# Software-pipelining of the attention loop: layer norm and residual update delayed by one batch, staging two batches ahead, value splitting moved to VectorE, expert accumulators and final store rearranged

A Trainium2 kernel in raw Bass, reviewed for correctness before it was run.

## The reference

~~~python
import numpy as np
import jax
import jax.numpy as jnp
def _softmax(x, axis=-1):
    return jax.nn.softmax(x, axis=axis)
def _gelu(x):
    return jax.nn.gelu(x, approximate=True)
def _silu(x):
    return jax.nn.silu(x)
def _sigmoid(x):
    return jax.nn.sigmoid(x)
def _layernorm(x, axis=-1, eps=1e-05):
    m = jnp.mean(x, axis=axis, keepdims=True)
    v = jnp.var(x, axis=axis, keepdims=True)
    return (x - m) / jnp.sqrt(v + eps)
def _scatter_add(tgt, idx, src, axis=0):
    return tgt.at[idx].add(src)
def _segment_sum(src, seg, n):
    return jax.ops.segment_sum(src, seg, n)
kernel_name = 'mk_prb_d1_jaxref_r8_417d11'
def setup_inputs(seed: int=0):
    np.random.seed(seed)
    _w = jnp.asarray
    def _L0_attn_setup():
        import jax, jax.numpy as jnp
        import numpy as np
        D_MODEL = 128
        H = 8
        S = 128
        HD = 128
        LV = 12
        B = 2
        T = 256
        def _level_structure(t, num_levels):
            idx = np.arange(t)
            d = idx[:, None] - idx[None, :]
            lvl = np.where(d <= 0, 0, np.floor(np.log2(np.maximum(d, 1))).astype(np.int64) + 1)
            lvl = np.minimum(lvl, num_levels - 1)
            mask = d >= 0
            return (jnp.asarray(lvl), jnp.asarray(mask))
        key = jax.random.key(seed)
        ks = jax.random.split(key, 8)
        sd = 1.0 / np.sqrt(D_MODEL)
        return {'x': jax.random.normal(ks[0], (B, T, D_MODEL), jnp.float32), 'Wq': jax.random.normal(ks[1], (H * S, D_MODEL), jnp.float32) * sd, 'Wk': jax.random.normal(ks[2], (H * S, D_MODEL), jnp.float32) * sd, 'Wv': jax.random.normal(ks[3], (H * HD, D_MODEL), jnp.float32) * sd, 'Wg': jax.random.normal(ks[4], (H, D_MODEL), jnp.float32) * sd, 'bg': jnp.zeros((H,), jnp.float32), 'Wdl': jax.random.normal(ks[5], (H * LV, D_MODEL), jnp.float32) * sd, 'Lparam': jnp.ones((H, LV), jnp.float32), 'Wo': jax.random.normal(ks[6], (D_MODEL, H * HD), jnp.float32) / np.sqrt(H * HD), 'ln_g': jnp.ones((D_MODEL,), jnp.float32), 'ln_b': jnp.zeros((D_MODEL,), jnp.float32)}
    _L0_attn_in = _L0_attn_setup()
    def _L0_ffn_setup():
        import jax, jax.numpy as jnp
        import numpy as np
        B, T, D, F, E = (2, 128, 128, 512, 8)
        EPS = 1e-06
        key = jax.random.key(seed)
        k = jax.random.split(key, 5)
        scale = 0.02
        return {'x': jax.random.normal(k[0], (B, T, D), dtype=jnp.float32), 'rms_w': jnp.ones((D,), dtype=jnp.float32), 'gate_w': jax.random.normal(k[1], (E, D), dtype=jnp.float32) * scale, 'W1': jax.random.normal(k[2], (E, D, F), dtype=jnp.float32) * scale, 'b1': jnp.zeros((E, F), dtype=jnp.float32), 'W2': jax.random.normal(k[3], (E, F, D), dtype=jnp.float32) * scale, 'b2': jnp.zeros((E, D), dtype=jnp.float32)}
    _L0_ffn_in = _L0_ffn_setup()
    _d = {'L0_attn_x': _L0_attn_in['x'], 'L0_attn_Wq': _L0_attn_in['Wq'], 'L0_attn_Wk': _L0_attn_in['Wk'], 'L0_attn_Wv': _L0_attn_in['Wv'], 'L0_attn_Wg': _L0_attn_in['Wg'], 'L0_attn_bg': _L0_attn_in['bg'], 'L0_attn_Wdl': _L0_attn_in['Wdl'], 'L0_attn_Lparam': _L0_attn_in['Lparam'], 'L0_attn_Wo': _L0_attn_in['Wo'], 'L0_attn_ln_g': _L0_attn_in['ln_g'], 'L0_attn_ln_b': _L0_attn_in['ln_b'], 'L0_ffn_rms_w': _L0_ffn_in['rms_w'], 'L0_ffn_gate_w': _L0_ffn_in['gate_w'], 'L0_ffn_W1': _L0_ffn_in['W1'], 'L0_ffn_b1': _L0_ffn_in['b1'], 'L0_ffn_W2': _L0_ffn_in['W2'], 'L0_ffn_b2': _L0_ffn_in['b2']}
    _x0 = _d['L0_attn_x']
    _d['L0_attn_x'] = jax.random.normal(jax.random.fold_in(jax.random.key(seed), 1), (32, 256, 128), dtype=_x0.dtype)
    del _x0
    return _d
def reference(L0_attn_x, L0_attn_Wq, L0_attn_Wk, L0_attn_Wv, L0_attn_Wg, L0_attn_bg, L0_attn_Wdl, L0_attn_Lparam, L0_attn_Wo, L0_attn_ln_g, L0_attn_ln_b, L0_ffn_rms_w, L0_ffn_gate_w, L0_ffn_W1, L0_ffn_b1, L0_ffn_W2, L0_ffn_b2):
    def _L0_attn_ref(x, Wq, Wk, Wv, Wg, bg, Wdl, Lparam, Wo, ln_g, ln_b):
        import jax, jax.numpy as jnp
        import numpy as np
        D_MODEL = 128
        H = 8
        S = 128
        HD = 128
        LV = 12
        B = 2
        T = 256
        def _level_structure(t, num_levels):
            idx = np.arange(t)
            d = idx[:, None] - idx[None, :]
            lvl = np.where(d <= 0, 0, np.floor(np.log2(np.maximum(d, 1))).astype(np.int64) + 1)
            lvl = np.minimum(lvl, num_levels - 1)
            mask = d >= 0
            return (jnp.asarray(lvl), jnp.asarray(mask))
        b, t, _ = x.shape
        q = (x @ Wq.T).reshape(b, t, H, S)
        k = (x @ Wk.T).reshape(b, t, H, S)
        v = (x @ Wv.T).reshape(b, t, H, HD)
        g = -jax.nn.softplus(x @ Wg.T + bg)
        dl = (x @ Wdl.T).reshape(b, t, H, LV)
        lam = jax.nn.softplus(dl + Lparam[None, None])
        G = jnp.cumsum(g, axis=1)
        lvl, mask = _level_structure(t, LV)
        scale = 1.0 / np.sqrt(S)
        scores = jnp.einsum('bthd,bshd->bhts', q, k) * scale
        Gh = G.transpose(0, 2, 1)
        logdecay = Gh[:, :, :, None] - Gh[:, :, None, :]
        logdecay = jnp.where(mask[None, None], logdecay, -jnp.inf)
        decay = jnp.exp(logdecay)
        lvl_oh = jax.nn.one_hot(lvl, LV, dtype=x.dtype)
        lamw = jnp.einsum('bthl,tsl->bhts', lam, lvl_oh)
        A = scores * decay * lamw
        y = jnp.einsum('bhts,bshd->bthd', A, v).reshape(b, t, H * HD)
        out = y @ Wo.T + x
        mu = out.mean(-1, keepdims=True)
        var = out.var(-1, keepdims=True)
        return (out - mu) * jax.lax.rsqrt(var + 1e-05) * ln_g + ln_b
    def _L0_ffn_ref(x, rms_w, gate_w, W1, b1, W2, b2):
        import jax, jax.numpy as jnp
        import numpy as np
        B, T, D, F, E = (2, 128, 128, 512, 8)
        EPS = 1e-06
        ms = jnp.mean(x * x, axis=-1, keepdims=True)
        xn = x * jax.lax.rsqrt(ms + EPS) * rms_w
        logits = jnp.einsum('btd,ed->bte', xn, gate_w)
        scores = jax.nn.softmax(logits, axis=-1)
        top1_idx = jnp.argmax(scores, axis=-1)
        top1_score = jnp.max(scores, axis=-1)
        out = jnp.zeros_like(xn)
        for e in range(E):
            h = jax.nn.silu(jnp.einsum('btd,df->btf', xn, W1[e]) + b1[e])
            ye = jnp.einsum('btf,fd->btd', h, W2[e]) + b2[e]
            out = jnp.where((top1_idx == e)[..., None], ye, out)
        return out * top1_score[..., None]
    x = L0_attn_x
    xn = _layernorm(x, axis=-1)
    x = x + _L0_attn_ref(xn, L0_attn_Wq, L0_attn_Wk, L0_attn_Wv, L0_attn_Wg, L0_attn_bg, L0_attn_Wdl, L0_attn_Lparam, L0_attn_Wo, L0_attn_ln_g, L0_attn_ln_b) + _L0_ffn_ref(xn, L0_ffn_rms_w, L0_ffn_gate_w, L0_ffn_W1, L0_ffn_b1, L0_ffn_W2, L0_ffn_b2)
    return x
_drawn_inputs = setup_inputs
def setup_inputs(seed=0):
    import zlib
    import numpy as np
    out = dict(_drawn_inputs(seed))
    spreads = {'L0_attn_bg': (0.0, 0.8),
     'L0_attn_Lparam': (1.0, 0.6),
     'L0_attn_ln_g': (1.0, 0.2),
     'L0_attn_ln_b': (0.0, 0.317),
     'L0_ffn_rms_w': (1.0, 0.6),
     'L0_ffn_b1': (0.0, 0.8),
     'L0_ffn_b2': (0.0, 0.8)}
    factors = {'L0_ffn_gate_w': 5.25, 'L0_ffn_W1': 8.0, 'L0_ffn_W2': 8.0}
    for name, (base, spread) in spreads.items():
        noise = np.random.default_rng([zlib.crc32(name.encode()), seed]).standard_normal(out[name].shape)
        drawn = base * np.exp(spread * noise) if base else spread * noise
        out[name] = jnp.asarray(drawn.astype(out[name].dtype))
    for name, factor in factors.items():
        out[name] = (out[name] * factor).astype(out[name].dtype)
    return out
~~~

## The kernel before

This version passed the check below.

Parts that the change does not touch are left out, as marked.

~~~python
from contextlib import ExitStack
import concourse.bass as bass
import numpy as np
from concourse import mybir
ALU = mybir.AluOpType
ACT = mybir.ActivationFunctionType
F32 = mybir.dt.float32
BF16 = mybir.dt.bfloat16
U16 = mybir.dt.uint16
AX_X = mybir.AxisListType.X
P = 128
NB, T, D = 32, 256, 128
H = 8
LV = 9
TW = 4
NP3 = 3
HG = 4
VR = NP3 * TW * LV
CR = NP3 * HG * LV
KR = VR + TW
LW = T - TW + P
NT = NB * T // P
E, F = 8, 512
FT = F // P
BIG = -1.0e30
LAM_MIN = 2.0 ** -63
UNITS = [(0, 0), (0, 1), (1, 1)]
ROUNDS = 16
R_T, R_DL, R_GATE, R_Z, R_U, R_GT, R_V = 0, 1, 2, 3, 7, 11, 12
HALF = NB // 2
XW = D + 4
C_RMS, C_SCORE = D, D + 1
ST = NT + E
GRP = 4
NG = NT // GRP
NS = 4
def bf16_bits(a):
    return (np.ascontiguousarray(a, np.float32).view(np.uint32) >> 16).astype(np.uint16)
def level_constants():
# ... lines 40 to 61 left out
    return {
        "c_level": bf16_bits(m), "c_own": own, "c_causal": bf16_bits(causal.reshape(TW, H * T)),
        "c_before": bf16_bits(np.triu(np.ones((P, P), np.float32), 1)), "c_all": bf16_bits(np.ones((P, P), np.float32)),
        "c_eid": np.tile(np.arange(E, dtype=np.float32), (P, 1)), "c_kP": np.tile(P * np.arange(NT, dtype=np.float32), (P, 1)),
        "c_tile": np.tile(np.arange(ST, dtype=np.float32), (P, 1)),
# ... lines 67 to 69 left out
def build(nc, a, out):
    ctx = ExitStack()
    with ctx:
        def sb(name, shape, dt=F32):
            return ctx.enter_context(nc.sbuf_tensor(name, shape, dt))
        def psum(name, shape):
            return ctx.enter_context(nc.psum_tensor(name, shape, F32))
        def sem(name):
            return ctx.enter_context(nc.semaphore(name))
# ... lines 79 to 128 left out
        u = sb("u", [P, 2, 2, H * D])
        val = sb("val", [KR, 2, H, T], BF16)
        negG = sb("negG", [P, 2, 4, HG])
        zz = sb("zz", [CR, 4, T])
        na = sb("na", [CR, 4, T])
        ones = sb("ones", [CR, T])
        gsum = sb("gsum", [CR, 2, T])
        lnlam = sb("lnlam", [CR, 2, T])
        v32 = sb("v32", [CR, 2, T])
        r32 = sb("r32", [CR, 2, T])
        vb = sb("vb", [CR, 2, T], BF16)
        vparts = sb("vparts", [CR, 2, T], BF16)
        expo = sb("expo", [P, 2, H, P])
        att = sb("att", [P, 2, H, P])
        o = sb("o", [P, 2, D])
        ostats = sb("ostats", [P, 2, 6])
        osum = sb("osum", [P, 2, 2])
        odif = sb("odif", [P, 2])
        omean = sb("omean", [P, 2])
# ... lines 148 to 203 left out
        act_misc = sem("act_misc")
        dve_misc = sem("dve_misc")
        zz_done = sem("zz_done")
        na_done = sem("na_done")
        ex_done = sem("ex_done")
        l1_done = sem("l1_done")
        sp_done = sem("sp_done")
        lnlam_done = sem("lnlam_done")
        scan_done = sem("scan_done")
        pool_step = sem("pool_step")
        parts_done = sem("parts_done")
        arg_full = sem("arg_full")
        exp_done = sem("exp_done")
        s_full = sem("s_full")
        mult_done = sem("mult_done")
        av_done = sem("av_done")
        ln_step = sem("ln_step")
        ostat_done = sem("ostat_done")
        olog_done = sem("olog_done")
# ... lines 223 to 264 left out
        XC = NT // 4
        rows_dram = nc.dram_tensor("rows_by_slot", (ST * P, XW), F32, kind="Internal").ap()
        y_dram = nc.dram_tensor("y_by_slot", (ST * P, D), F32, kind="Internal").ap()
# ... lines 268 to 270 left out
        ACT_ROUNDS = [R_T] + [R_Z + k for k in range(4)] + [R_U + k for k in range(4)]
        DVE_ROUNDS = [R_DL, R_GATE, R_GT] + [R_V + k for k in range(4)]
# ... lines 273 to 286 left out
        def _(sp):
            for c in range(4):
                sp.dma_start(x_all[:, c * XC:(c + 1) * XC, :], x_dram[:, c * XC:(c + 1) * XC, :]).then_inc(xload[c], 16)
            for dst, name in ((ident, "c_ident"), (own, "c_own"), (minus, "c_minus"), (zbias, "zbias"), (lng, "lng"), (lnb, "lnb"),
                              (gate, "gate"), (rmsw, "rmsw"), (eid, "c_eid"), (kP, "c_kP"), (tileid, "c_tile"), (prow, "c_prow"), (bias32, "bias")):
                sp.dma_start(dst[:], a[name]).then_inc(loads, 16)
            sp.dma_start(wdl[:].rearrange("p g c -> p (g c)"), a["wdl"]).then_inc(loads, 16)
            sp.dma_start(wg[:].rearrange("p g c -> p (g c)"), a["wg"]).then_inc(loads, 16)
            sp.dma_start(level[:], a["c_level"].bitcast(BF16)).then_inc(loads, 16)
            sp.dma_start(rep[:].rearrange("p h v -> p (h v)"), a["c_rep"].bitcast(BF16)).then_inc(loads, 16)
            for k in range(2):
                sp.dma_start(val[VR:KR, k].rearrange("p h t -> p (h t)"), a["c_causal"].bitcast(BF16)).then_inc(loads, 16)
            for dst, name in ((before, "c_before"), (allones, "c_all")):
                sp.dma_start(dst[:], a[name].bitcast(BF16)).then_inc(loads, 16)
            for k in range(4):
                sp.dma_start(wstage[:, k, :], a["w4"][k]).then_inc(wloads, 16)
            sp.wait_ge(mn_full, 4)
            sp.dma_start(wstage[:].rearrange("p a b -> p (a b)"), a["w1"]).then_inc(w1_loaded, 16)
            sp.dma_start(w2[:].rearrange("p e t d -> p (e t d)"), a["w2"]).then_inc(w1_loaded, 16)
            sp.wait_ge(zero_set, 1)
            sp.dma_start(rows_tiles, rowst[:, 0:1, :].broadcast_to([P, ST, XW])).then_inc(zeroed, 16)
            for q in range(4):
                sp.wait_ge(row_out[q], 16 * HALF)
            sp.wait_ge(av_done, 3 * HALF)
            for q in range(NS):
                sp.dma_start(xs[:, q, :], rows_tiles[:, q, :]).then_inc(xs_in[q], 16)
            for q in range(NS):
                sp.wait_ge(xf_done, q + 1)
                sp.dma_start(xs[:, q, :], rows_tiles[:, NS + q, :]).then_inc(xs_in[q], 16)
            def exchange(k, q, last):
                sp.wait_ge(yx_done, k + 1)
                sp.dma_start(y_tiles[:, bass.ds(k, 1), :], yb[:, q:q + 1, :]).then_inc(y_out[q], 16)
                if not last:
                    sp.wait_ge(xf_done, k + (NS + 1))
                    sp.dma_start(xs[:, q:q + 1, :], rows_tiles[:, bass.ds(k + 2 * NS, 1), :]).then_inc(xs_in[q], 16)
            with sp.Fori(0, ST // NS - 2) as i:
                for q in range(NS):
                    exchange(NS * i + q, q, False)
            for k in range(ST - 2 * NS, ST):
                exchange(k, k % NS, True)
            with sp.Fori(0, HALF) as i:
                sp.wait_ge(got_added, 4 * i + 4)
                sp.dma_start(out_dram[:, bass.ds(4 * i, 4), :], x_all[:, bass.ds(4 * i, 4), :]).then_inc(stored, 16)
            sp.wait_ge(stored, 16 * HALF)
        LOADS = 21 * 16
        @block.tensor
        def _(pe):
            def mn_products():
                pe.wait_ge(wloads, 64)
                for k in range(4):
                    src = 2 * (k // 2)
                    for q in range(4):
                        h = 4 * (k % 2) + q
                        dst = (sc[:, k % 2] if k < 2 else acc[:, k % 2].rearrange("p (h d) -> p h d", d=D))[:, q]
                        mm = nc.tensor.matmul(dst, wstage[:, src, h * D:(h + 1) * D], wstage[:, src + 1, h * D:(h + 1) * D],
                                              start=True, stop=True)
                    mm.then_inc(mn_full, 1)
            def r_turn(b, k, first):
                pe.wait_ge(xnb_done, b * 1 + 1)
                emptied(pe, b, R_T, first)
                for n in range(2):
                    mm = nc.tensor.transpose(misc[:, R_T % 2, n * P:(n + 1) * P], xnb[:, n], ident[:])
                mm.then_inc(misc_full, 1)
            def r_values(b, k, first):
                pe.wait_ge(act_misc, b * len(ACT_ROUNDS) + 1)
                for r, w in ((R_DL, wdl), (R_GATE, wg)):
                    emptied(pe, b, r, first)
                    for g in range(2):
                        mm = nc.tensor.matmul(misc[0:CR, r % 2, g * T:(g + 1) * T], w[:, g, :], xnT[:, k, :], start=True, stop=True)
                    mm.then_inc(misc_full, 1)
            def r_z(b, k, first):
                for r in range(4):
                    emptied(pe, b, R_Z + r, first)
                    for q in range(2):
                        mm = nc.tensor.matmul(misc[:, (R_Z + r) % 2, q * T:(q + 1) * T], m_all[:, 2 * r + q, :], xnT[:, k, :],
                                              start=True, stop=True)
                    mm.then_inc(misc_full, 1)
            def r_u(b, k, first):
                for r in range(4):
# ... lines 366 to 386 left out
            def arguments(b, k, n, first):
# ... lines 388 to 392 left out
                for j in range(P // TW):
                    t = qt * P + j * TW
                    w = T - TW - (t - ks * P)
                    mm = nc.tensor.matmul(arg[:, j // 16, :, (j % 16) * TW:(j % 16 + 1) * TW], level[:, w:w + P],
                                          val[:, k, :, t:t + TW], start=(j % 16 == 0), stop=True, skip_group_check=True)
                mm.then_inc(arg_full, 1)
            def scores(b, k, n, first):
                ks, qt = UNITS[n]
                if n == 0:
                    pe.wait_ge(act_misc, b * len(ACT_ROUNDS) + len(ACT_ROUNDS))
                for half in range(2):
                    if not (first and n == 0):
                        pe.wait_ge(mult_done, 6 * b + (2 * n + half - 1))
                    nc.tensor.matmul(sc[:, half], xnT[:, k, ks * P:(ks + 1) * P], zT[:, k, 4 * half:4 * half + 4, qt * P:(qt + 1) * P],
                                     start=True, stop=True).then_inc(s_full, 1)
            def weigh(b, k, n, first):
                ks, qt = UNITS[n]
                m = (3 * k + n) % 2
                if n == 0 and not first:
                    pe.wait_ge(ln_step, 4 * b - 3)
                for h in range(H):
                    if h % 4 == 0:
                        pe.wait_ge(mult_done, 6 * b + (2 * n + h // 4 + 1))
                    mm = nc.tensor.matmul(acc[:, qt, 0:D], att[:, m, h, :], u[:, k, ks, h * D:(h + 1) * D],
                                          start=(h == 0 and n < 2), stop=(h == H - 1 and n != 1))
                mm.then_inc(av_done, 1)
            def body(b, k, nxt, first=False):
                c, kn = b + 1, 1 - k
                arguments(b, k, 0, first)
                scores(b, k, 0, first)
                if nxt:
                    r_turn(c, kn, False)
                    r_values(c, kn, False)
                arguments(b, k, 1, first)
                scores(b, k, 1, first)
                if nxt:
                    r_z(c, kn, False)
                weigh(b, k, 0, first)
                arguments(b, k, 2, first)
                scores(b, k, 2, first)
                if nxt:
# ... lines 434 to 439 left out
            def router():
                def turn_group(j, k):
                    pe.wait_ge(staged, j + 1)
                    for n in range(GRP):
                        mm = nc.tensor.transpose(arg_bank[k][:, n * P:(n + 1) * P], stage[k][:, n, :], ident[:])
                    mm.then_inc(turned, 1)
                def logit_group(j, k):
                    pe.wait_ge(unturned, j + 1)
                    for n in range(GRP):
                        mm = nc.tensor.matmul(misc[:, 0, bass.ds((j * GRP + n) * E, E)], stageT[k][:, n * P:(n + 1) * P], gate[:],
                                              start=True, stop=True, skip_group_check=True)
                    mm.then_inc(logit_full, 1)
                pe.wait_ge(gate_ready, 1)
                turn_group(0, 0)
# ... lines 454 to 461 left out
            def ranks():
                pe.wait_ge(onehot_done, 1)
                nc.tensor.matmul(arg_bank[0], before[:], onehot, start=True, stop=True)
                nc.tensor.matmul(arg_bank[1], allones[:], onehot, start=True, stop=True).then_inc(rank_full, 1)
            def experts():
                def expert_of(n, k):
                    return nc.tensor.value_load(texpi[0:1, bass.ds(k, 1)], min_val=0, max_val=E - 1)
                def turn_rows(k, q):
                    pe.wait_ge(xf_done, k + 1)
                    nc.tensor.transpose(sc[:, q % 2, 0, :], xf[:, q % 2, :], ident[:]).then_inc(xT_full, 1)
                def hidden(k, q):
                    e = expert_of(0, k)
# ... lines 474 to 476 left out
                    nc.tensor.matmul(arg_bank[q % 2], xfT[:, q % 2, :], w1[:, bass.ds(e, 1), :].rearrange("p a f -> p (a f)"),
                                     start=False, stop=True).then_inc(h_full, 1)
                def turn_hidden(k, q):
                    pe.wait_ge(h_done, k + 1)
                    for t in range(FT):
                        mm = nc.tensor.transpose(misc[:, q % 2, t * P:(t + 1) * P], hb[:, q % 2, t * P:(t + 1) * P], ident[:])
                    mm.then_inc(hT_full, 1)
                def project(k, q):
                    e = expert_of(1, k)
                    pe.wait_ge(hT_done, k + 1)
                    if not (isinstance(k, int) and k < 2):
                        pe.wait_ge(yx_done, k - 1)
                    nc.tensor.matmul(acc[:, q % 2, 0:D], sel[:, q, :], bparts[:, F:F + D], start=True, stop=False)
                    for t in range(FT):
                        mm = nc.tensor.matmul(acc[:, q % 2, 0:D], hT[:, q % 2, t * P:(t + 1) * P],
                                              w2[:, bass.ds(e, 1), t, :].rearrange("p a d -> p (a d)"), start=False, stop=(t == FT - 1))
                    mm.then_inc(yx_full, 1)
                pe.wait_ge(w1_ready, 1)
                pe.wait_ge(w1_loaded, 32)
                pe.wait_ge(act_misc, len(ACT_ROUNDS) * (HALF + 1))
                pe.wait_ge(dve_misc, len(DVE_ROUNDS) * (HALF + 1))
                pe.wait_ge(mult_done, 6 * HALF)
                pe.wait_ge(ln_step, 4 * HALF - 3)
                staggered(((2, turn_rows), (1, hidden), (0, turn_hidden), (-1, project)), pe)
                pe.wait_ge(yx_done, ST)
            mn_products()
            pe.wait_ge(loads, LOADS)
            pe.wait_ge(mn_used, 4)
            router()
            ranks()
            pe.wait_ge(sorted_, 1)
            r_turn(0, 0, True)
# ... lines 509 to 523 left out
        def _(act):
# ... lines 525 to 572 left out
            def softlog(b, k):
                act.wait_ge(na_done, b + 1)
                nc.scalar.activation(na[:], na[:], ACT.Exp).then_inc(ex_done, 1)
                act.wait_ge(ex_done, b + 1)
                nc.scalar.activation(na[:], na[:], ACT.Ln, bias=epsc[0:CR, 1:2]).then_inc(l1_done, 1)
            def loglam(b, k):
                act.wait_ge(sp_done, b + 1)
                nc.scalar.activation(lnlam[:], zz[:, 0:2, :], ACT.Ln, bias=epsc[0:CR, 2:3]).then_inc(lnlam_done, 1)
            def z_out(b, k):
                for r in range(4):
                    evac(b, R_Z + r, zT[:, k, 2 * r:2 * r + 2, :], misc[:, (R_Z + r) % 2, :].rearrange("p (h t) -> p h t", h=2))
            def u_out(b, k):
                for r in range(4):
                    evac(b, R_U + r, u[:, k, r // 2, (r % 2) * 512:(r % 2 + 1) * 512], misc[:, (R_U + r) % 2, :])
            def exps(b, k, n, first):
                ks, qt = UNITS[n]
                m = (3 * k + n) % 2
# ... lines 590 to 592 left out
                for h in range(H):
                    ins = nc.scalar.activation(expo[:, m, h, :].rearrange("p (a c) -> p a c", a=2), arg[:, :, h, :], ACT.Exp,
                                               bias=negG[:, k, 2 * ks + h // HG, h % HG:h % HG + 1])
                ins.then_inc(exp_done, 1)
            def out_rstd(b):
                act.wait_ge(ostat_done, b + 1)
                nc.scalar.activation(orstd[:], odev[:], ACT.Ln, bias=epsc[:, 0:1], scale=1.0 / D).then_inc(olog_done, 1)
                act.wait_ge(olog_done, b + 1)
                nc.scalar.activation(orstd[:], orstd[:], ACT.Exp, scale=-0.5).then_inc(orstd_done, 1)
            def body(b, k, nxt, first=False):
                c, kn = b + 1, 1 - k
                exps(b, k, 0, first)
                if nxt:
                    turn(c, kn)
                    softlog(c, kn)
                exps(b, k, 1, first)
                if nxt:
                    z_out(c, kn)
                    loglam(c, kn)
                exps(b, k, 2, first)
                if nxt:
                    u_out(c, kn)
                out_rstd(b)
            router()
            turn(0, 0)
            softlog(0, 0)
            z_out(0, 0)
            loglam(0, 0)
            u_out(0, 0)
            body(0, 0, True, True)
            body(1, 1, True)
            with act.Fori(1, HALF // 2) as i:
# ... lines 625 to 632 left out
        def moments(dve, st, total, diff, mu, dv, done, c):
            nc.vector.tensor_tensor(diff[:], st[:, :, 1], st[:, :, 4], ALU.subtract).then_inc(done, 1)
            nc.vector.tensor_tensor(total[:], st[:, :, 1:3], st[:, :, 4:6], ALU.add).then_inc(done, 1)
            dve.wait_ge(done, c + 2)
            nc.vector.tensor_tensor(diff[:], diff[:], diff[:], ALU.mult).then_inc(done, 1)
            nc.vector.tensor_scalar(mu[:], total[:, :, 0], 0.5, None, ALU.mult).then_inc(done, 1)
            dve.wait_ge(done, c + 4)
            return nc.vector.scalar_tensor_tensor(out=dv[:], in0=diff[:], scalar=D / 4.0, in1=total[:, :, 1], op0=ALU.mult, op1=ALU.add)
        @block.vector
        def _(dve):
# ... lines 643 to 667 left out
            def logits(b, k):
                for r, at in ((R_DL, 0), (R_GATE, 2)):
                    dve.wait_ge(misc_full, ROUNDS * b + (r + 1))
                    for g in range(2):
                        ins = nc.vector.tensor_scalar(zz[:, at + g, :], misc[0:CR, r % 2, g * T:(g + 1) * T], zbias[:, at + g:at + g + 1],
                                                      None, ALU.add)
                        if g == 0:
                            ins.then_inc(zz_done, 1)
                        else:
                            ins.then_inc(dve_misc, 1)
                dve.wait_ge(zz_done, 2 * b + 2)
                dve.wait_ge(dve_misc, len(DVE_ROUNDS) * b + 2)
                nc.vector.scalar_tensor_tensor(out=na[:], in0=zz[:], scalar=-1.0, in1=zz[:], op0=ALU.mult, op1=ALU.min).then_inc(na_done, 1)
            def softplus_scan(b, k):
                dve.wait_ge(l1_done, b + 1)
                nc.vector.scalar_tensor_tensor(out=zz[:], in0=zz[:], scalar=0.0, in1=na[:], op0=ALU.max, op1=ALU.add).then_inc(sp_done, 1)
                dve.wait_ge(sp_done, b + 1)
                for g in range(2):
                    nc.vector.tensor_tensor_scan(gsum[:, g, :], ones[:], zz[:, 2 + g, :], 0.0, ALU.mult, ALU.subtract).then_inc(scan_done, 1)
            def gates_out(b, k):
                dve.wait_ge(misc_full, ROUNDS * b + (R_GT + 1))
                src = misc[:, R_GT % 2, 0:4 * CR].rearrange("p (a c) -> p a c", a=4)[:, :, 0:HG * LV].rearrange("p a (h l) -> p a h l", l=LV)[:, :, :, 0]
                nc.vector.tensor_scalar(negG[:, k], src, -1.0, None, ALU.mult).then_inc(dve_misc, 1)
            def values_out(b, k):
                for r in range(4):
                    dve.wait_ge(misc_full, ROUNDS * b + (R_V + r + 1))
                    nc.vector.tensor_tensor(val[0:VR, k, 2 * r:2 * r + 2, :], misc[0:VR, (R_V + r) % 2, :].rearrange("p (h t) -> p h t", h=2),
                                            own[:].rearrange("p (a t) -> p a t", a=1).broadcast_to([VR, 2, T]), ALU.mult).then_inc(dve_misc, 1)
            def products(b, k, n, first):
                m = (3 * k + n) % 2
                dve.wait_ge(exp_done, 3 * b + (n + 1))
                if not (first and n < 2):
                    dve.wait_ge(av_done, 3 * b + (n - 1))
                for half in range(2):
                    dve.wait_ge(s_full, 6 * b + (2 * n + half + 1))
                    nc.vector.tensor_tensor(att[:, m, 4 * half:4 * half + 4, :], sc[:, half], expo[:, m, 4 * half:4 * half + 4, :],
                                            ALU.mult).then_inc(mult_done, 1)
            def norm_out(b, k, first):
                dve.wait_ge(av_done, 3 * b + 3)
                if not first:
                    dve.wait_ge(y_step, 3 * b)
                nc.vector.tensor_tensor(o[:], acc[:, :, 0:D], xn_all[:, bass.ds(2 * b, 2), 0:D], ALU.add).then_inc(ln_step, 1)
                dve.wait_ge(ln_step, 4 * b + 1)
                for n in range(2):
                    nc.vector.bn_stats(ostats[:, n, :], o[:, n, :]).then_inc(ln_step, 1)
                dve.wait_ge(ln_step, 4 * b + 3)
                moments(dve, ostats, osum, odif, omean, odev, omom_step, 4 * b).then_inc(ostat_done, 1)
                dve.wait_ge(orstd_done, b + 1)
                nc.vector.tensor_scalar(y[:, 0, :], o[:, 0, :], omean[:, 0:1], orstd[:, 0:1], ALU.subtract, ALU.mult).then_inc(ln_step, 1)
                nc.vector.tensor_scalar(y[:, 1, :], o[:, 1, :], omean[:, 1:2], orstd[:, 1:2], ALU.subtract, ALU.mult).then_inc(y_done, 1)
            def body(b, k, nxt, first=False):
                c, kn = b + 1, 1 - k
                products(b, k, 0, first)
                if nxt:
                    logits(c, kn)
                products(b, k, 1, first)
                if nxt:
                    softplus_scan(c, kn)
                products(b, k, 2, first)
                if nxt:
                    gates_out(c, kn)
                    values_out(c, kn)
                norm_out(b, k, first)
            def sort():
                count = [0]
                def then(ins):
                    count[0] += 1
                    ins.then_inc(sort_step, 1)
                    dve.wait_ge(sort_step, count[0])
                def te(x):
                    return x.rearrange("p (t e) -> p t e", e=E)
                def over_e(col):
                    return col.rearrange("p (t a) -> p t a", a=1).broadcast_to([P, NT, E])
                def over_t(row, n=NT):
                    return row.rearrange("p (a e) -> p a e", a=1).broadcast_to([P, n, E])
                logit, gap, low, oh, pos, carry = grid[0], grid[1], grid[2], grid[3], grid[4], grid[5]
# ... lines 744 to 790 left out
            def experts():
                def scale_rows(k, q):
                    dve.wait_ge(xs_in[q], 16 * ((k - q) // NS) + 16 if isinstance(k, int) else 4 * (k - q) + 16)
                    if not (isinstance(k, int) and k < 2):
                        dve.wait_ge(xT_full, k - 1)
                    nc.vector.tensor_scalar(xf[:, q % 2, :], xs[:, q, 0:D], xs[:, q, C_RMS:C_RMS + 1], None, ALU.mult).then_inc(xf_done, 1)
                def select(k, q):
                    if not (isinstance(k, int) and k < NS):
                        dve.wait_ge(yx_full, k - 3)
                    nc.vector.tensor_scalar(sel[:, q, :], ones128[0:NP3 * E, :], tsel[:, bass.ds(k, 1)], None, ALU.mult).then_inc(sel_done, 1)
                def hidden_turned(k, q):
                    dve.wait_ge(hT_full, k + 1)
                    if not (isinstance(k, int) and k < 2):
                        dve.wait_ge(yx_full, k - 1)
                    nc.vector.tensor_copy(hT[:, q % 2, :], misc[:, q % 2, :]).then_inc(hT_done, 1)
                def output(k, q):
                    dve.wait_ge(yx_full, k + 1)
                    if not (isinstance(k, int) and k < NS):
                        dve.wait_ge(y_out[q], 16 * ((k - q) // NS) if isinstance(k, int) else 4 * (k - q))
                    nc.vector.tensor_copy(yb[:, q, :], acc[:, q % 2, 0:D]).then_inc(yx_done, 1)
                staggered(((3, scale_rows), (2, select), (0, hidden_turned), (-1, output)), dve)
            nc.vector.memset(rowst[:, 0, :], 0.0).then_inc(zero_set, 1)
            sort()
            logits(0, 0)
            softplus_scan(0, 0)
            gates_out(0, 0)
            values_out(0, 0)
            body(0, 0, True, True)
            body(1, 1, True)
            with dve.Fori(1, HALF // 2) as i:
                body(2 * i, 0, True)
                body(2 * i + 1, 1, True)
            experts()
            with dve.Fori(HALF // 2, NB // 2 - 1) as i:
                body(2 * i, 0, True)
                body(2 * i + 1, 1, True)
            body(NB - 2, 0, True)
            body(NB - 1, 1, False)
        @block.gpsimd
        def _(pool):
            def wide(col, n):
                return col.rearrange("p (a c) -> p a c", a=1).broadcast_to([CR, 2, n])
            def pair(t):
                return t[:].rearrange("p (a d) -> p a d", a=1).broadcast_to([P, 2, D])
            def stage_x(b):
                nc.gpsimd.tensor_copy(xnb[:], xn_all[:, bass.ds(2 * b, 2), 0:D]).then_inc(xnb_done, 1)
            def parts(b):
                pool.wait_ge(lnlam_done, b + 1)
                pool.wait_ge(scan_done, 2 * b + 2)
                nc.gpsimd.tensor_tensor(vb[:], lnlam[:], gsum[:], ALU.add).then_inc(pool_step, 1)
                nc.gpsimd.tensor_tensor(v32[:], lnlam[:], gsum[:], ALU.add).then_inc(pool_step, 1)
                pool.wait_ge(pool_step, 6 * b + 2)
                nc.gpsimd.tensor_tensor(r32[:], vb[:], wide(minus[:, 0:1], T), ALU.mult).then_inc(pool_step, 1)
                pool.wait_ge(pool_step, 6 * b + 3)
                nc.gpsimd.tensor_tensor(vb[:], v32[:], r32[:], ALU.add).then_inc(pool_step, 1)
                nc.gpsimd.tensor_tensor(v32[:], v32[:], r32[:], ALU.add).then_inc(pool_step, 1)
                pool.wait_ge(pool_step, 6 * b + 5)
                nc.gpsimd.tensor_tensor(r32[:], vb[:], wide(minus[:, 1:2], T), ALU.mult).then_inc(pool_step, 1)
                pool.wait_ge(pool_step, 6 * b + 6)
                nc.gpsimd.tensor_tensor(vparts[:], v32[:], r32[:], ALU.add).then_inc(parts_done, 1)
            def finish(b):
                pool.wait_ge(y_done, b + 1)
                pool.wait_ge(ln_step, 4 * b + 4)
                nc.gpsimd.tensor_tensor(y[:], y[:], pair(lng), ALU.mult).then_inc(y_step, 1)
                pool.wait_ge(y_step, 3 * b + 1)
                nc.gpsimd.tensor_tensor(y[:], y[:], pair(lnb), ALU.add).then_inc(y_step, 1)
                pool.wait_ge(y_step, 3 * b + 2)
                xb = x_all[:, bass.ds(2 * b, 2), :]
                nc.gpsimd.tensor_tensor(xb, xb, y[:], ALU.add).then_inc(y_step, 1)
            def carry_wait():
                nc.gpsimd.tensor_tensor(idle[:], idle0[:], idle0[:], ALU.add)
            def send_rows(b):
                for q in range(4):
                    if not isinstance(b, int):
                        pool.wait_ge(row_out[q], 16 * b)
                    nc.gpsimd.tensor_copy(rowst[:, q:q + 1, :], xn_all[:, bass.ds(4 * b + q, 1), :]).then_inc(row_copy, 1)
                    nc.gpsimd.tensor_copy(slotst[:, q:q + 1], slot[:, bass.ds(4 * b + q, 1)]).then_inc(row_copy, 1)
                    pool.wait_ge(row_copy, 8 * b + (2 * q + 2))
                    carry_wait()
                    nc.gpsimd.indirect_dma_start(out=rows_dram, out_offset=bass.IndirectOffsetOnAxis(ap=slotst[:, q:q + 1], axis=0),
                                                 in_=rowst[:, q, :], in_offset=None).then_inc(row_out[q], 16)
            def fetch_rows(b):
                for q in range(4):
                    nc.gpsimd.tensor_copy(slotst[:, q:q + 1], slot[:, bass.ds(4 * (b - HALF) + q, 1)]).then_inc(slot_copy, 1)
                    pool.wait_ge(slot_copy, 4 * b + (q + 1 - 4 * HALF))
                    carry_wait()
                    nc.gpsimd.indirect_dma_start(out=got[:, q, :], out_offset=None, in_=y_dram,
                                                 in_offset=bass.IndirectOffsetOnAxis(ap=slotst[:, q:q + 1], axis=0)).then_inc(got_in[q], 16)
            def add_rows(b):
                pool.wait_ge(y_step, 3 * b + 3)
                for q in range(4):
                    pool.wait_ge(got_in[q], 16 * b + (16 - 16 * HALF))
                    xb = x_all[:, bass.ds(4 * (b - HALF) + q, 1), :]
                    score = xn_all[:, bass.ds(4 * (b - HALF) + q, 1), C_SCORE:C_SCORE + 1].broadcast_to([P, 1, D])
                    nc.gpsimd.tensor_tensor(got[:, q:q + 1, :], got[:, q:q + 1, :], score, ALU.mult).then_inc(got_scored, 1)
                    pool.wait_ge(got_scored, 4 * b + (q + 1 - 4 * HALF))
                    nc.gpsimd.tensor_tensor(xb, xb, got[:, q:q + 1, :], ALU.add).then_inc(got_added, 1)
            def body(b, nxt, half):
                if half:
                    if not (isinstance(b, int) and b == HALF):
                        pool.wait_ge(got_added, 4 * b - 4 * HALF)
                    fetch_rows(b)
                if nxt:
                    pool.wait_ge(misc_full, ROUNDS * b + 1)
                    stage_x(b + 1)
                    parts(b + 1)
                if not half:
                    send_rows(b)
                finish(b)
                if half:
                    add_rows(b)
            pool.wait_ge(loads, LOADS)
            bw = lambda c: prow[:, c:c + 1].broadcast_to([NP3 * E, F + D])
            steps = [(bparts, bias32, None), (biasr, bparts, 1), (bias32, bias32, biasr), (bparts, bias32, None),
                     (biasr, bparts, 2), (bparts, bias32, biasr)]
            for n, (dst, src, by) in enumerate(steps):
                if by is None:
                    ins = nc.gpsimd.tensor_copy(dst[:], src[:])
                elif isinstance(by, int):
                    ins = nc.gpsimd.tensor_tensor(dst[:], src[:], bw(by), ALU.mult)
                else:
                    ins = nc.gpsimd.tensor_tensor(dst[:], src[:], by[:], ALU.add)
                ins.then_inc(bias_step, 1)
                pool.wait_ge(bias_step, n + 1)
            nc.gpsimd.tensor_scalar(gate[:], gate[:], rmsw[:, 0:1], None, ALU.mult).then_inc(gate_ready, 1)
            def stage_group(j, k):
                pool.wait_ge(xn_done, GRP * j + GRP)
                if not (isinstance(j, int) and j < 2):
                    pool.wait_ge(turned, j - 1)
                nc.gpsimd.tensor_copy(stage[k], xn_all[:, bass.ds(GRP * j, GRP), 0:D]).then_inc(staged, 1)
            stage_group(0, 0)
            stage_group(1, 1)
            with pool.Fori(1, NG // 2) as i:
                stage_group(2 * i, 0)
                stage_group(2 * i + 1, 1)
            pool.wait_ge(w1_loaded, 32)
            nc.gpsimd.tensor_scalar(wstage[:].rearrange("p a b -> p (a b)"), wstage[:].rearrange("p a b -> p (a b)"), rmsw[:, 0:1], None,
                                    ALU.mult).then_inc(w1_ready, 1)
            pool.wait_ge(const_set, 8)
            pool.wait_ge(xn_done, NT)
            stage_x(0)
            parts(0)
            pool.wait_ge(sorted_, 1)
            pool.wait_ge(zeroed, 16)
            body(0, True, False)
            with pool.Fori(1, HALF) as i:
                body(i, True, False)
            for q in range(NS):
                pool.wait_ge(y_out[q], 16 * (ST // NS))
            body(HALF, True, True)
            with pool.Fori(HALF + 1, NB - 1) as i:
                body(i, True, True)
            body(NB - 1, False, True)
NAMES = ["x", "wdl", "wg", "zbias", "lng", "lnb", "w4", "c_level", "c_own", "c_causal", "c_rep", "c_minus", "c_ident",
         "gate", "rmsw", "bias", "w1", "w2", "c_before", "c_all", "c_eid", "c_kP", "c_tile", "c_prow"]
def kernel(**inputs):
    import numpy as _np
    import concourse.bacc as _bacc
    from concourse import mybir as _mybir
    from concourse.bass_utils import run_bass_kernel_spmd as _run
    g = {n: _np.asarray(v) for n, v in inputs.items()}
    wdl = g["L0_attn_Wdl"].reshape(H, 12, D)[:, :LV].reshape(2, HG * LV, D)
# ... lines 953 to 955 left out
    rows = lambda w: _np.tile(w, (1, NP3, 1)).transpose(2, 0, 1).reshape(D, 2 * CR)
    by_head = lambda w: w.reshape(H, D, D).transpose(1, 0, 2).reshape(D, H * D)
    data = {
        "x": g["L0_attn_x"].reshape(NB * T, D),
        "wdl": rows(wdl), "wg": rows(wgr),
        "zbias": _np.tile(_np.concatenate([lp, bg]), (1, NP3)).T,
        "lng": _np.tile(g["L0_attn_ln_g"][None], (P, 1)), "lnb": _np.tile(g["L0_attn_ln_b"][None], (P, 1)),
# ... lines 963 to 965 left out
        "bias": _np.tile(_np.concatenate([g["L0_ffn_b1"], g["L0_ffn_b2"]], 1), (NP3, 1)),
# ... lines 967 to 972 left out
    for name in NAMES:
        v = _np.ascontiguousarray(data[name])
        arrays[f"in_{name}"] = v
        args[name] = nc.dram_tensor(f"in_{name}", v.shape, _mybir.dt.from_np(v.dtype), kind="ExternalInput").ap()
    out = nc.dram_tensor("out_0", (NB * T, D), _mybir.dt.from_np(_np.dtype("float32")), kind="ExternalOutput").ap()
# ... lines 978 to 981 left out
~~~

## The change

The change shortens the per-batch critical path. The output layer norm of batch b-1 now runs inside batch b, the transpose round of the next batch is issued first, and GpSimd stages rows two batches ahead. The three-way bf16 split moves from GpSimd to VectorE as fused multiply-adds, which removes `r32`. The expert phase uses columns `D:2D` of `acc`, so the last attention sums of the first half stay in place until their delayed layer norm reads them. The last four output tiles are stored separately, once the final residual update is done.

~~~diff
--- before.py
+++ after.py
@@ -134,9 +134,8 @@
         ones = sb("ones", [CR, T])
         gsum = sb("gsum", [CR, 2, T])
         lnlam = sb("lnlam", [CR, 2, T])
         v32 = sb("v32", [CR, 2, T])
-        r32 = sb("r32", [CR, 2, T])
         vb = sb("vb", [CR, 2, T], BF16)
         vparts = sb("vparts", [CR, 2, T], BF16)
         expo = sb("expo", [P, 2, H, P])
         att = sb("att", [P, 2, H, P])
@@ -209,9 +208,9 @@
         l1_done = sem("l1_done")
         sp_done = sem("sp_done")
         lnlam_done = sem("lnlam_done")
         scan_done = sem("scan_done")
-        pool_step = sem("pool_step")
+        part_step = sem("part_step")
         parts_done = sem("parts_done")
         arg_full = sem("arg_full")
         exp_done = sem("exp_done")
         s_full = sem("s_full")
@@ -323,11 +322,13 @@
                 for q in range(NS):
                     exchange(NS * i + q, q, False)
             for k in range(ST - 2 * NS, ST):
                 exchange(k, k % NS, True)
-            with sp.Fori(0, HALF) as i:
+            with sp.Fori(0, HALF - 1) as i:
                 sp.wait_ge(got_added, 4 * i + 4)
                 sp.dma_start(out_dram[:, bass.ds(4 * i, 4), :], x_all[:, bass.ds(4 * i, 4), :]).then_inc(stored, 16)
+            sp.wait_ge(y_step, 3 * NB)
+            sp.dma_start(out_dram[:, NT - 4:NT, :], x_all[:, NT - 4:NT, :]).then_inc(stored, 16)
             sp.wait_ge(stored, 16 * HALF)
         LOADS = 21 * 16
         @block.tensor
         def _(pe):
@@ -417,12 +418,13 @@
                                           start=(h == 0 and n < 2), stop=(h == H - 1 and n != 1))
                 mm.then_inc(av_done, 1)
             def body(b, k, nxt, first=False):
                 c, kn = b + 1, 1 - k
+                if nxt:
+                    r_turn(c, kn, False)
                 arguments(b, k, 0, first)
                 scores(b, k, 0, first)
                 if nxt:
-                    r_turn(c, kn, False)
                     r_values(c, kn, False)
                 arguments(b, k, 1, first)
                 scores(b, k, 1, first)
                 if nxt:
@@ -485,19 +487,18 @@
                     e = expert_of(1, k)
                     pe.wait_ge(hT_done, k + 1)
                     if not (isinstance(k, int) and k < 2):
                         pe.wait_ge(yx_done, k - 1)
-                    nc.tensor.matmul(acc[:, q % 2, 0:D], sel[:, q, :], bparts[:, F:F + D], start=True, stop=False)
+                    nc.tensor.matmul(acc[:, q % 2, D:2 * D], sel[:, q, :], bparts[:, F:F + D], start=True, stop=False)
                     for t in range(FT):
-                        mm = nc.tensor.matmul(acc[:, q % 2, 0:D], hT[:, q % 2, t * P:(t + 1) * P],
+                        mm = nc.tensor.matmul(acc[:, q % 2, D:2 * D], hT[:, q % 2, t * P:(t + 1) * P],
                                               w2[:, bass.ds(e, 1), t, :].rearrange("p a d -> p (a d)"), start=False, stop=(t == FT - 1))
                     mm.then_inc(yx_full, 1)
                 pe.wait_ge(w1_ready, 1)
                 pe.wait_ge(w1_loaded, 32)
                 pe.wait_ge(act_misc, len(ACT_ROUNDS) * (HALF + 1))
                 pe.wait_ge(dve_misc, len(DVE_ROUNDS) * (HALF + 1))
                 pe.wait_ge(mult_done, 6 * HALF)
-                pe.wait_ge(ln_step, 4 * HALF - 3)
                 staggered(((2, turn_rows), (1, hidden), (0, turn_hidden), (-1, project)), pe)
                 pe.wait_ge(yx_done, ST)
             mn_products()
             pe.wait_ge(loads, LOADS)
@@ -600,20 +601,24 @@
                 act.wait_ge(olog_done, b + 1)
                 nc.scalar.activation(orstd[:], orstd[:], ACT.Exp, scale=-0.5).then_inc(orstd_done, 1)
             def body(b, k, nxt, first=False):
                 c, kn = b + 1, 1 - k
+                if nxt:
+                    turn(c, kn)
                 exps(b, k, 0, first)
-                if nxt:
-                    turn(c, kn)
+                if not first:
+                    out_rstd(b - 1)
+                if nxt:
                     softlog(c, kn)
                 exps(b, k, 1, first)
                 if nxt:
                     z_out(c, kn)
                     loglam(c, kn)
                 exps(b, k, 2, first)
                 if nxt:
                     u_out(c, kn)
-                out_rstd(b)
+                else:
+                    out_rstd(b)
             router()
             turn(0, 0)
             softlog(0, 0)
             z_out(0, 0)
@@ -701,11 +706,22 @@
                 for half in range(2):
                     dve.wait_ge(s_full, 6 * b + (2 * n + half + 1))
                     nc.vector.tensor_tensor(att[:, m, 4 * half:4 * half + 4, :], sc[:, half], expo[:, m, 4 * half:4 * half + 4, :],
                                             ALU.mult).then_inc(mult_done, 1)
-            def norm_out(b, k, first):
+            def parts(b):
+                dve.wait_ge(lnlam_done, b + 1)
+                dve.wait_ge(scan_done, 2 * b + 2)
+                nc.vector.tensor_tensor(v32[:], lnlam[:], gsum[:], ALU.add).then_inc(part_step, 1)
+                for n in range(2):
+                    dve.wait_ge(part_step, 4 * b + (2 * n + 1))
+                    nc.vector.tensor_copy(vb[:], v32[:]).then_inc(part_step, 1)
+                    dve.wait_ge(part_step, 4 * b + (2 * n + 2))
+                    ins = nc.vector.scalar_tensor_tensor(out=(v32, vparts)[n][:], in0=vb[:], scalar=minus[:, n:n + 1], in1=v32[:],
+                                                         op0=ALU.mult, op1=ALU.add)
+                    ins.then_inc(part_step if n == 0 else parts_done, 1)
+            def norm_out(b, k):
                 dve.wait_ge(av_done, 3 * b + 3)
-                if not first:
+                if not (isinstance(b, int) and b == 0):
                     dve.wait_ge(y_step, 3 * b)
                 nc.vector.tensor_tensor(o[:], acc[:, :, 0:D], xn_all[:, bass.ds(2 * b, 2), 0:D], ALU.add).then_inc(ln_step, 1)
                 dve.wait_ge(ln_step, 4 * b + 1)
                 for n in range(2):
@@ -717,18 +733,22 @@
                 nc.vector.tensor_scalar(y[:, 1, :], o[:, 1, :], omean[:, 1:2], orstd[:, 1:2], ALU.subtract, ALU.mult).then_inc(y_done, 1)
             def body(b, k, nxt, first=False):
                 c, kn = b + 1, 1 - k
                 products(b, k, 0, first)
+                if not first:
+                    norm_out(b - 1, k)
                 if nxt:
                     logits(c, kn)
                 products(b, k, 1, first)
                 if nxt:
                     softplus_scan(c, kn)
                 products(b, k, 2, first)
                 if nxt:
+                    parts(c)
                     gates_out(c, kn)
                     values_out(c, kn)
-                norm_out(b, k, first)
+                else:
+                    norm_out(b, k)
             def sort():
                 count = [0]
                 def then(ins):
                     count[0] += 1
@@ -806,14 +826,15 @@
                 def output(k, q):
                     dve.wait_ge(yx_full, k + 1)
                     if not (isinstance(k, int) and k < NS):
                         dve.wait_ge(y_out[q], 16 * ((k - q) // NS) if isinstance(k, int) else 4 * (k - q))
-                    nc.vector.tensor_copy(yb[:, q, :], acc[:, q % 2, 0:D]).then_inc(yx_done, 1)
+                    nc.vector.tensor_copy(yb[:, q, :], acc[:, q % 2, D:2 * D]).then_inc(yx_done, 1)
                 staggered(((3, scale_rows), (2, select), (0, hidden_turned), (-1, output)), dve)
             nc.vector.memset(rowst[:, 0, :], 0.0).then_inc(zero_set, 1)
             sort()
             logits(0, 0)
             softplus_scan(0, 0)
+            parts(0)
             gates_out(0, 0)
             values_out(0, 0)
             body(0, 0, True, True)
             body(1, 1, True)
@@ -827,28 +848,12 @@
             body(NB - 2, 0, True)
             body(NB - 1, 1, False)
         @block.gpsimd
         def _(pool):
-            def wide(col, n):
-                return col.rearrange("p (a c) -> p a c", a=1).broadcast_to([CR, 2, n])
             def pair(t):
                 return t[:].rearrange("p (a d) -> p a d", a=1).broadcast_to([P, 2, D])
             def stage_x(b):
                 nc.gpsimd.tensor_copy(xnb[:], xn_all[:, bass.ds(2 * b, 2), 0:D]).then_inc(xnb_done, 1)
-            def parts(b):
-                pool.wait_ge(lnlam_done, b + 1)
-                pool.wait_ge(scan_done, 2 * b + 2)
-                nc.gpsimd.tensor_tensor(vb[:], lnlam[:], gsum[:], ALU.add).then_inc(pool_step, 1)
-                nc.gpsimd.tensor_tensor(v32[:], lnlam[:], gsum[:], ALU.add).then_inc(pool_step, 1)
-                pool.wait_ge(pool_step, 6 * b + 2)
-                nc.gpsimd.tensor_tensor(r32[:], vb[:], wide(minus[:, 0:1], T), ALU.mult).then_inc(pool_step, 1)
-                pool.wait_ge(pool_step, 6 * b + 3)
-                nc.gpsimd.tensor_tensor(vb[:], v32[:], r32[:], ALU.add).then_inc(pool_step, 1)
-                nc.gpsimd.tensor_tensor(v32[:], v32[:], r32[:], ALU.add).then_inc(pool_step, 1)
-                pool.wait_ge(pool_step, 6 * b + 5)
-                nc.gpsimd.tensor_tensor(r32[:], vb[:], wide(minus[:, 1:2], T), ALU.mult).then_inc(pool_step, 1)
-                pool.wait_ge(pool_step, 6 * b + 6)
-                nc.gpsimd.tensor_tensor(vparts[:], v32[:], r32[:], ALU.add).then_inc(parts_done, 1)
             def finish(b):
                 pool.wait_ge(y_done, b + 1)
                 pool.wait_ge(ln_step, 4 * b + 4)
                 nc.gpsimd.tensor_tensor(y[:], y[:], pair(lng), ALU.mult).then_inc(y_step, 1)
@@ -876,28 +881,26 @@
                     carry_wait()
                     nc.gpsimd.indirect_dma_start(out=got[:, q, :], out_offset=None, in_=y_dram,
                                                  in_offset=bass.IndirectOffsetOnAxis(ap=slotst[:, q:q + 1], axis=0)).then_inc(got_in[q], 16)
             def add_rows(b):
-                pool.wait_ge(y_step, 3 * b + 3)
+                pool.wait_ge(y_step, 3 * b)
                 for q in range(4):
                     pool.wait_ge(got_in[q], 16 * b + (16 - 16 * HALF))
                     xb = x_all[:, bass.ds(4 * (b - HALF) + q, 1), :]
                     score = xn_all[:, bass.ds(4 * (b - HALF) + q, 1), C_SCORE:C_SCORE + 1].broadcast_to([P, 1, D])
                     nc.gpsimd.tensor_tensor(got[:, q:q + 1, :], got[:, q:q + 1, :], score, ALU.mult).then_inc(got_scored, 1)
                     pool.wait_ge(got_scored, 4 * b + (q + 1 - 4 * HALF))
                     nc.gpsimd.tensor_tensor(xb, xb, got[:, q:q + 1, :], ALU.add).then_inc(got_added, 1)
-            def body(b, nxt, half):
+            def body(b, half, first=False, more=True):
+                if not first:
+                    finish(b - 1)
                 if half:
-                    if not (isinstance(b, int) and b == HALF):
-                        pool.wait_ge(got_added, 4 * b - 4 * HALF)
                     fetch_rows(b)
-                if nxt:
-                    pool.wait_ge(misc_full, ROUNDS * b + 1)
-                    stage_x(b + 1)
-                    parts(b + 1)
-                if not half:
+                else:
                     send_rows(b)
-                finish(b)
+                if more:
+                    pool.wait_ge(misc_full, ROUNDS * b + (ROUNDS + 1))
+                    stage_x(b + 2)
                 if half:
                     add_rows(b)
             pool.wait_ge(loads, LOADS)
             bw = lambda c: prow[:, c:c + 1].broadcast_to([NP3 * E, F + D])
@@ -928,20 +931,24 @@
                                     ALU.mult).then_inc(w1_ready, 1)
             pool.wait_ge(const_set, 8)
             pool.wait_ge(xn_done, NT)
             stage_x(0)
-            parts(0)
+            pool.wait_ge(misc_full, 1)
+            stage_x(1)
             pool.wait_ge(sorted_, 1)
             pool.wait_ge(zeroed, 16)
-            body(0, True, False)
+            body(0, False, first=True)
             with pool.Fori(1, HALF) as i:
-                body(i, True, False)
+                body(i, False)
             for q in range(NS):
                 pool.wait_ge(y_out[q], 16 * (ST // NS))
-            body(HALF, True, True)
-            with pool.Fori(HALF + 1, NB - 1) as i:
-                body(i, True, True)
-            body(NB - 1, False, True)
+            body(HALF, True)
+            with pool.Fori(HALF + 1, NB - 2) as i:
+                body(i, True)
+            body(NB - 2, True, more=False)
+            body(NB - 1, True, more=False)
+            pool.wait_ge(got_added, 4 * HALF)
+            finish(NB - 1)
 NAMES = ["x", "wdl", "wg", "zbias", "lng", "lnb", "w4", "c_level", "c_own", "c_causal", "c_rep", "c_minus", "c_ident",
          "gate", "rmsw", "bias", "w1", "w2", "c_before", "c_all", "c_eid", "c_kP", "c_tile", "c_prow"]
 def kernel(**inputs):
     import numpy as _np
~~~

## The check

The check is the build for the chip, then a run in the instruction-level simulator with its race detector on. The run must end, and the outputs must be finite and agree with the reference within bounds. The ways it can end:

A. it passes
B. a data race: two accesses to the same memory (SBUF, PSUM or DRAM) that nothing orders, a PSUM bank conflict among them
C. a semaphore race: a wait that different increments can meet, or an increment or clear that is not ordered with a wait and can change what the wait sees
D. deadlock or hang: instructions wait on each other for ever, whether the build finds the cycle, the simulator stops, or the run times out
E. NaN or inf turns up in an output or on the way
F. wrong values: finite, but they differ from the reference by more than the check allows
G. a read of memory that was never written or still holds another tile's data, or an access out of bounds
H. the build refuses the kernel: no space, an operand or instruction that the hardware rules do not allow, or a check of the builder such as low-precision accumulation
I. the chip stops the program with an error

## The review, before the run

**`acc` across the expert phase.** `norm_out(HALF-1)` now runs in VectorE's `body(HALF)`, after `experts()`, and PE no longer waits on `ln_step` before the experts.
- `project` writes `acc[:, q % 2, D:2D]` with `start=True`. The Trainium skill's PSUM page says this clears written-bits over the bank but not data, so columns `0:D` survive. `r_values` already relies on this with two `start=True` halves in one bank.
- All `weigh` groups of batch HALF-1 are closed before the experts begin.
- VectorE reads `0:D` only after it has waited for the last `yx_full`. PE does not touch `acc` again until `pe.wait_ge(ln_step, 4 * b - 3)`, which is the first increment of `norm_out(b-1)`. No bank conflict remains.

**`parts` on VectorE.** `part_step` gets four increments per batch: add, copy, fused op, copy.
- The waits are 4b+1, 4b+2, 4b+3 and 4b+4, each directly before its consumer.
- `lnlam` is rewritten only after `sp_done` of the next batch, which follows the waited add.
- `vparts` is rewritten after `values_out` of the previous batch has waited for PE's R_V rounds. That wait also covers `v32` and `vb` transitively through `parts_done`.
- With `minus` as the per-part 0/-1 selector, the new formulas give the same hi, mid and low parts. The operands share start partition 0, and `v32` in place is elementwise.

**`xnb` and `misc_full`.** `stage_x(b+2)` waits for 16b+17, the R_T round of batch b+1, so the single buffer is free.
- The prologue stages 0, waits for 1, then stages 1.
- The loops and the two `more=False` bodies stage exactly up to NB-1. `r_turn(c)` needs `xnb_done` c+1, which matches.

**Cycle check over one body.**
- PE `r_turn(c)` needs only `values_out(b)` and staging done in the previous GpSimd body.
- ACT runs `turn(c)`, `exps(b,0)`, `out_rstd(b-1)`, `softlog(c)`.
- VectorE runs `products(b,0)`, `norm_out(b-1)`, `logits(c)`. `norm_out(b-1)` needs `y_step` 3(b-1), given by `finish(b-2)` in GpSimd's `body(b-1)`.
- `parts(c)` needs `loglam(c)`, which ACT runs before `exps(b,2)`. No loop closes.
- Around the experts, `send_rows(HALF-1)` and `stage_x(HALF+1)` do not need `norm_out(HALF-1)`.
- The last body runs both pending norms on ACT and VectorE.

**`xnT`.** The earlier `turn(c)` overwrites the half last read by `scores(b-1,2)`. PE issues `r_turn(c)` after that read, and `misc_full` carries the order.

**`x_all` and the stores.** `add_rows(b)` touches batches 2(b-16) and 2(b-16)+1, and `y_step` 3b covers every finish up to b-1.
- That is enough for b up to 30.
- For b=31, only batch 31 is still unfinished. `finish(31)` waits for `got_added` 64, which is all 16*4 increments.
- Store i needs `finish(2i+1)`, and 2i+1 <= 15+i holds for i <= 14, which is exactly the shortened loop.
- The last store waits for `y_step` 96. The store count is 15+1, so `stored` reaches 256.

**Least trust: `got`.** The wait on `got_added` before `fetch_rows` is gone.
- The gather into `got[:, q, :]` must follow the adds of `add_rows(b-1)` that read it.
- GpSimd now runs `finish(b-1)` in between and waits on `y_step` and `slot_copy`. Later instructions on the same in-order engine raise both, so the adds have retired.
- `exps` shows the same convention: only the last of eight activations increments `exp_done`. A detector that refused it for GpSimd would report a race here.

**Build.** SBUF shrinks by `r32`. The shown code has no remaining use of `r32`, `pool_step` or `wide`. The affine indices with `b - 1` stay in range because the loops start at 1 or later.

Chances: A 81%, B 8%, C 2%, D 3%, E 1%, F 2%, G 1%, H 2%, I 0%.
Forecast: A

## The result

The version passed the check.

## Why

The check passed, so every wait is met, the detector found no unordered pair, and the values are within bounds. The lines below carry the riskiest places. Every slip described is not run.

**`acc` over the expert phase.** `norm_out(15)` now stands in VectorE's `body(16)`, after `experts()`.
- The sums of batch 15 therefore lie unread in `acc[:, :, 0:D]` while the experts run, and `project` and `output` use `D:2*D` of the same banks. A `start=True` there resets written-bits over the bank but keeps the data in the columns it does not write.
- VectorE reads the sums only after its last `dve.wait_ge(yx_full, k + 1)`. PE next writes `acc` in `weigh(16, ...)`, behind `pe.wait_ge(ln_step, 4 * b - 3)`, which is 61, the first increment of `norm_out(15)`.
- Staying on `0:D` without the old wait would overwrite those sums.
- Keeping the old wait would hang. On PE, `ln_step` 61 stands before the expert work. On VectorE, `experts()` stands before `norm_out(15)`. The norms of batches 0 to 14 give only 60, so PE would wait for VectorE while VectorE's `experts()` waits for PE's `xT_full`.

**`xnb`.** `stage_x(b + 2)` waits for `ROUNDS * b + (ROUNDS + 1)`, the R_T round of batch b+1, which reads the single buffer. The old value `ROUNDS * b + 1` would let the copy run against that transpose. The prologue stages 0 and 1, and bodies 0 to 29 stage 2 to 31, so nothing is missing or extra.

**`x_all` and the stores.**
- `add_rows(b)` waits for `y_step` 3b, so finishes 0 to b-1 are done. Store i follows `add_rows(16+i)` and needs `finish(2i+1)`. The condition 2i+1 <= 15+i holds for i up to 14, the last trip of `sp.Fori(0, HALF - 1)`.
- The last four tiles need `finish(31)`. GpSimd issues it after `got_added` 64, and the store waits for `y_step` 96. `stored` gets 15+1 increments of 16, which makes 256.
- With the old loop, store 15 would wait only for `got_added` 64 and could read batch 31 before its residual update.

**`parts`.** The four increments of `part_step` per batch meet waits 4b+1 to 4b+4 on one engine. Both forms compute `v32 + minus * bf16(v32)` twice, so the split is the same. `lnlam` is rewritten after the next `sp_done`, which VectorE issues after it has waited for the add.

**`got`.** The next gather stands after `finish(b-1)` and after `pool.wait_ge(slot_copy, ...)`. Both wait on increments of GpSimd instructions issued after the adds that read `got`. The pass shows the detector accepts this chain.

**Order of the engines.** `norm_out(b-1)` needs `orstd_done` b, which ACT gives after `exps(b,0)`; ACT needs nothing from VectorE's later steps for it. `finish(b-1)` follows, and staging for b+2 comes behind it, one body before PE needs it.

**Not settled.** `emptied`, `evac`, the R_V rounds and the PE wait on `parts_done` are among the lines left out. No timing is shown, so whether the new order is faster is open.

## On a chip

No run on a chip is shown. The reuse of `got` rests on a later GpSimd instruction's semaphore covering earlier ones: the Trainium skill's page "GPSIMD Engine Reference" says each core takes instructions in turn and an instruction completes when all eight are done, which supports it, but it also warns that consecutive instructions are no barrier between cores. That the expert matmuls leave `0:D` of `acc` intact rests on the PSUM page's silicon measurement that only bits are cleared.

## The review in hindsight

The forecast was right. The deciding step was to place `norm_out(15)` after `experts()` and follow the consequences: the removed `ln_step` wait, the move to `D:2*D`, and the later `pe.wait_ge(ln_step, 4 * b - 3)` that keeps PE off the bank. The second was the inequality 2i+1 <= 15+i, which ties the shortened store loop to the delayed `finish`.

One step is thin. For `got`, the review wrote that "Later instructions on the same in-order engine raise both, so the adds have retired", without dealing with the eight GpSimd cores that run apart from each other. For the reads of `got` the conclusion stands, because each core works in order and the later instruction's increment needs all eight, but that argument was missing. The review did mark this as the place of least trust.

The review also noted that PE no longer waits on `ln_step` before the experts, but did not say that keeping that wait would have hung the kernel. That is an omission, not an error.

## What to carry to other kernels

When a stage is delayed by one trip, list every buffer that now lives longer, and check each phase between the loops that uses the same bank or region. Recompute every wait that counted the delayed stage: one that stays may now stand before its own increment, and one that goes must leave another order behind. Check the last trips with numbers, since a store or update that trailed the stage safely may overtake it only there. When a wait is dropped because a later instruction's semaphore covers it, say why that semaphore implies the earlier ones are complete on that engine.
